# A change to a kernel

A Trainium2 kernel in Tile for eight cores. Each change is traced through the code before it is run; then its result is given, and at the end why.

## The inputs

From the reference program:

~~~python
kernel_name = 'mk_recurrent_d1_jaxref_r4_18858b'
~~~

The reference program's inputs, by name, type and shape, before any split over the cores:

~~~text
L0_attn_X: bfloat16 [2, 1024, 512]
L0_attn_W_in: bfloat16 [1536, 512]
L0_attn_b_in: bfloat16 [1536]
L0_attn_W_out: bfloat16 [512, 512]
L0_attn_b_out: bfloat16 [512]
L0_ffn_gate_w: bfloat16 [512, 1536]
L0_ffn_up_w: bfloat16 [512, 1536]
L0_ffn_down_w: bfloat16 [1536, 512]
L0_ffn_gate_scale: bfloat16 [1536]
L0_ffn_up_scale: bfloat16 [1536]
L0_ffn_down_scale: bfloat16 [512]
~~~

## The kernel

This version passes the check below.

~~~python
from contextlib import ExitStack
import numpy as np
import ml_dtypes
import concourse.bass as bass
import concourse.tile as tile
from concourse import mybir
from concourse.libnrt import PhysicalAddress, logical_to_physical_core_id
from concourse.masks import make_identity
from concourse.replica_groups import CoreAddress, get_dma_mask_from_physical
A = mybir.AluOpType
AF = mybir.ActivationFunctionType
DT = mybir.dt
BF, F32, F16, I16 = DT.bfloat16, DT.float32, DT.float16, DT.int16
GROUPS = [list(range(8))]
NI = 12
CH = 256
LOG_ONE = float(2.0**-8 * (1 + 2.0**-13))
RND = float(1.5 * 2.0**30)
def input_shard_spec():
    eight = ("core_a", "core_b", "hbm")
    return {
        "L0_attn_X": ("core_a", ("core_b", "hbm"), None),
        "L0_attn_W_out": (eight, None),
        "L0_ffn_down_w": (None, eight),
    }
def _tables():
    inv = 1.0 / 10000.0 ** (np.arange(0, 256, 2, dtype=np.float32) / np.float32(256))
    fr = np.arange(1024, dtype=np.float32)[:, None] * inv.astype(np.float32)[None, :]
    cos, sin = np.cos(fr), np.sin(fr)
    c4, s4 = cos.reshape(1024, 4, 1, 32), sin.reshape(1024, 4, 1, 32)
    tok = np.concatenate(
        [
            np.concatenate([c4, c4], axis=2).reshape(1024, 256),
            np.concatenate([-s4, s4], axis=2).reshape(1024, 256),
        ],
        axis=1,
    )
    tok = np.concatenate([tok, tok], axis=0)
    tr = np.stack(
        [
            np.concatenate([cos[j * 256 : j * 256 + 256].T, sin[j * 256 : j * 256 + 256].T], axis=1)
            for j in (0, 1, 2, 3, 0, 1, 2, 3)
        ]
    )
    mask = np.zeros((8, 128, 8, 4), np.float32)
    for r in range(8):
        mask[r, :, (r // 4) * 4 : (r // 4) * 4 + 4, :] = 1.0
    mask = mask.reshape(8, 128, 32)
    return tok.astype(ml_dtypes.bfloat16), tr.astype(ml_dtypes.bfloat16), mask
def kernel(tc: tile.TileContext, ins: dict, outs: list) -> None:
    nc = tc.nc
    V, S, G, T = nc.vector, nc.scalar, nc.gpsimd, nc.tensor
    x_in, w_in, b_in = ins["L0_attn_X"], ins["L0_attn_W_in"], ins["L0_attn_b_in"]
    w_out, b_out = ins["L0_attn_W_out"], ins["L0_attn_b_out"]
    gw, uw, dw = ins["L0_ffn_gate_w"], ins["L0_ffn_up_w"], ins["L0_ffn_down_w"]
    gs, us, ds = ins["L0_ffn_gate_scale"], ins["L0_ffn_up_scale"], ins["L0_ffn_down_scale"]
    out = outs[0]
    tab_tok, tab_tr, tab_mask = _tables()
    d_tok = nc.inline_tensor(tab_tok, name="rope_tok")
    d_tr = nc.inline_tensor(tab_tr, name="rope_tr")
    d_mask = nc.inline_tensor(tab_mask, name="group_mask")
    AC, DV, PL, PE, SP = (mybir.EngineType.Activation, mybir.EngineType.DVE, mybir.EngineType.Pool,
                          mybir.EngineType.PE, mybir.EngineType.SP)
    with (
        tc.tile_pool(name="c", bufs=1) as c,
        tc.tile_pool(name="wk", bufs=3) as wk,
        tc.tile_pool(name="w2", bufs=2) as w2,
        tc.tile_pool(name="pgu", bufs=4, space=bass.MemoryType.PSUM) as pgu,
        tc.tile_pool(name="pkv", bufs=4, space=bass.MemoryType.PSUM) as pkv,
        tc.manual_schedule(engines={AC, DV, PE, PL, SP}),
        ExitStack() as stack,
    ):
        wK = c.tile([128, 8, 4, 128], BF, name="wK")
        wQ = c.tile([128, 8, 4, 128], BF, name="wQ")
        aall = c.tile([128, 8, 4], F32, name="aall")
        allo = c.tile([128, 8, 2, 512], BF, name="allo")
        rd = [c.tile([128, 8, 6, 64], BF, name=f"rd{j}") for j in range(2)]
        cc = stack.enter_context(
            tc.collective(
                replica_groups=GROUPS,
                shared_outs=[wK[:], wQ[:], aall[:], allo[:], rd[0][:], rd[1][:]],
                sems=11,
            )
        )
        x = c.tile([128, 2, 512], BF, name="x")
        xv = x_in[0, :, :].rearrange("(m p) d -> p m d", p=128)
        nc.sync.dma_start(out=x[:, 0, :], in_=xv[:, 0, :])
        nc.scalar.dma_start(out=x[:, 1, :], in_=xv[:, 1, :])
        rg = c.tile([128, 6, 4, CH], BF, name="rg")
        ru = c.tile([128, 6, 4, CH], BF, name="ru")
        dws = c.tile([128, 12, 64], BF, name="dws")
        gv = gw[:, :].rearrange("(k p) i -> p k i", p=128)
        uv = uw[:, :].rearrange("(k p) i -> p k i", p=128)
        dv = dw[:, :].rearrange("(t p) e -> p t e", p=128)
        def load_gu(ch, q):
            sl = slice(ch * CH, ch * CH + CH)
            a = q.dma_start(out=rg[:, ch, :, :], in_=gv[:, :, sl])
            q.dma_start(out=ru[:, ch, :, :], in_=uv[:, :, sl])
            return a
        load_gu(0, nc.scalar)
        pid = nc.sync.partition_id()
        wi = c.tile([64, 3, 512], BF, name="wi")
        nc.sync.dma_start(
            out=wi[:], in_=w_in[:, :].rearrange("(t r) e -> r t e", t=3)[bass.ds(pid * 64, 64), :, :]
        )
        ident = c.tile([128, 128], BF, name="ident")
        make_identity(nc, ident[:])
        sc = c.tile([24, 128], BF, name="sc")
        rows = c.tile([1, 512], BF, name="rows")
        nc.gpsimd.dma_start(out=sc[0:12, :], in_=gs[:].rearrange("(t p) -> t p", p=128))
        nc.gpsimd.dma_start(out=sc[12:24, :], in_=us[:].rearrange("(t p) -> t p", p=128))
        nc.gpsimd.dma_start(out=rows[:], in_=b_in[0:512].unsqueeze(0))
        load_gu(1, nc.sync)
        wo = c.tile([64, 512], BF, name="wo")
        nc.sync.dma_start(out=wo[:], in_=w_out[:, :])
        load_gu(2, nc.sync)
        warm = c.tile([128, 512], BF, name="warm")
        V.memset(warm[:], 0.0)
        ones = c.tile([1, 128], BF, name="ones")
        V.memset(ones[:], 1.0)
        mhalf = c.tile([128, 2], F32, name="mhalf")
        V.memset(mhalf[:], -0.5)
        wsil = c.tile([128, 8], BF, name="wsil")
        S.activation(wsil[:], warm[:, 0:8], AF.Silu)
        def bank(shape, pool=pgu, name="gu"):
            p = pool.tile([128, 8, 128], BF, name=name)
            if shape == "bf16":
                return p
            return p[:].bitcast(F32).rearrange("p (a b) c -> p a (b c)", a=2)
        pw = bank("f32", pkv, "kv").rearrange("p a b -> p (a b)")
        def warm_up(n):
            for _ in range(n):
                T.matmul(pw, warm[:, 0:128], warm[:], start=True, stop=True)
        def q1(raw, e):
            h = raw.bitcast(F16)
            if e is S:
                S.activation(h, raw, AF.Copy, scale=LOG_ONE)
            else:
                e.tensor_scalar(h, raw, LOG_ONE, 1.0, A.mult, A.mult)
        def q2(raw):
            V.tensor_scalar(raw.bitcast(I16), raw.bitcast(I16), RND, RND, A.add, A.subtract)
        gr = [rg[:, ch, :, :].rearrange("p k c -> p (k c)") for ch in range(6)]
        ur = [ru[:, ch, :, :].rearrange("p k c -> p (k c)") for ch in range(6)]
        dr = dws[:].rearrange("p t c -> p (t c)")
        gq, uq = (t[:].bitcast(F16) for t in (rg, ru))
        dq = [t[:].bitcast(F16) for t in rd]
        st = c.tile([128, 2, 6], F32, name="st")
        mv = c.tile([128, 2, 2], F32, name="mv")
        ve = c.tile([128, 2], F32, name="ve")
        rstd = c.tile([128, 2], F32, name="rstd")
        xn = c.tile([128, 2, 512], BF, name="xn")
        xT = c.tile([128, 4, 256], BF, name="xT")
        def stats(m):
            V.bn_stats(st[:, m, :], x[:, m, :])
            V.bn_aggr(mv[:, m, :], st[:, m, :])
            V.tensor_scalar(ve[:, m : m + 1], mv[:, m, 1:2], 1e-5, None, A.add)
            G.tensor_tensor(rstd[:, m : m + 1], ve[:, m : m + 1], mhalf[:, 0:1], A.pow)
        def normalize(m):
            V.tensor_scalar(xn[:, m, :], x[:, m, :], mv[:, m, 0:1], rstd[:, m : m + 1], A.subtract, A.mult)
        def x_transpose(m):
            p = bank("bf16")
            for k in range(4):
                T.transpose(p[:, k, :], xn[:, m, k * 128 : k * 128 + 128], ident[:])
            (V.tensor_copy if m else S.copy)(xT[:, :, m * 128 : m * 128 + 128], p[:, 0:4, :])
        bkv = c.tile([128, 1024], BF, name="bkv")
        bob = c.tile([128, 512], BF, name="bob")
        dsb = c.tile([128, 512], BF, name="dsb")
        wKs = c.tile([128, 4, 128], BF, name="wKs")
        wQs = c.tile([128, 4, 128], BF, name="wQs")
        def kv_transpose():
            p = bank("bf16", pkv, "kv")
            for k in range(4):
                for t in range(2):
                    T.transpose(p[:, 2 * k + t, 0:64], wi[:, t + 1, k * 128 : k * 128 + 128], ident[0:64, 0:64])
            return S.copy(
                wKs[:].rearrange("p k (t q c) -> p (k t) q c", t=2, q=2),
                p[:, :, 0:64].rearrange("p n (c q) -> p n q c", q=2),
            )
        def qo_transpose():
            p = bank("bf16", pkv, "kv")
            for k in range(4):
                T.transpose(p[:, k, 0:64], wi[:, 0, k * 128 : k * 128 + 128], ident[0:64, 0:64])
                o0 = (k // 2) * 256 + k % 2
                T.transpose(p[:, 4 + k, 0:64], wo[:, o0 : o0 + 255 : 2], ident[0:64, 0:64])
            return p
        def qo_copy(p):
            S.copy(
                wQs[:, :, 0:64].rearrange("p k (q c) -> p k q c", q=2),
                p[:, 0:4, 0:64].rearrange("p k (c q) -> p k q c", q=2),
            )
            return S.copy(wQs[:, :, 64:128], p[:, 4:8, 0:64])
        def share(dst, src, sem, pattern):
            inc = cc.remote_dma_broadcast_einops(dst[:], src[:], remote_sem=cc.sems[sem], repeat=pattern)
            return lambda: cc.wait_inc(cc.sems[sem], inc, acquire=[dst[:]])
        def load_behind(load, ins):
            tc.add_manual_dep(
                load.ins, ins.ins.name,
                mybir.DependencyInfo(mybir.DependencyClass.Sync, mybir.DependencyReason.DATA),
                reason="loads behind the broadcast",
            )
        warm_up(9)
        stats(0)
        stats(1)
        normalize(0)
        q1(gr[0], V)
        q1(ur[0], S)
        normalize(1)
        x_transpose(0)
        sent_kv = kv_transpose()
        q2(gr[0])
        x_transpose(1)
        warm_up(2)
        q2(ur[0])
        wait_kv = share(wK, wKs, 6, "R p k c -> S p R k c")
        p = bank("bf16", pkv, "kv")
        T.transpose(p[:, 0, 0:24], sc[:], ident[0:24, 0:24])
        scol = c.tile([128, 24], F32, name="scol")
        V.tensor_scalar(scol[:], p[:, 0, 0:24], 256.0, None, A.mult)
        bq = c.tile([128, 4], F32, name="bq")
        def bias_q():
            p = bank("f32", pkv, "kv")
            for b in range(4):
                o0 = (b // 2) * 256 + b % 2
                T.matmul(p[:, 0, b : b + 1], rows[:, o0 : o0 + 255 : 2], ones[:, 0:1], start=True, stop=True)
            S.copy(bq[:], p[:, 0, 0:4])
        hT = c.tile([128, NI, 256], BF, name="hT")
        def gate_up(i):
            p = bank("f32")
            for j, w in enumerate((gq, uq)):
                o = i % 2 * 128
                for k in range(4):
                    T.matmul(p[:, j, :], w[:, i // 2, k, o : o + 128], xT[:, k, :], start=(k == 0), stop=(k == 3))
            sl = wk.tile([128, 256], BF, name="sil")
            S.activation(sl[:], p[:, 0, :], AF.Silu, scale=scol[:, i : i + 1])
            if i < 4:
                return p, sl
            ub = wk.tile([128, 256], BF, name="ub")
            S.activation(ub[:], p[:, 1, :], AF.Copy, scale=scol[:, 12 + i : 13 + i])
            return ub, sl
        def fuse(i, t):
            if i < 4:
                V.scalar_tensor_tensor(hT[:, i, :], t[0][:, 1, :], scol[:, 12 + i : 13 + i], t[1][:], A.mult, A.mult)
            else:
                V.tensor_tensor(hT[:, i, :], t[0][:], t[1][:], A.mult)
        def chunk(ch, *q, mid=None):
            a = gate_up(2 * ch)
            for r in q:
                q2(r)
            fuse(2 * ch, a)
            if mid is not None:
                mid()
            b = gate_up(2 * ch + 1)
            fuse(2 * ch + 1, b)
        ctok = c.tile([128, 2, 512], BF, name="ctok")
        ctr = c.tile([128, 512], BF, name="ctr")
        msk = c.tile([128, 32], F32, name="msk")
        load_behind(nc.sync.dma_start(out=bkv[:], in_=b_in[512:1536].partition_broadcast(128)), sent_kv)
        nc.sync.dma_start(out=rg[:, 3, :, :], in_=gv[:, :, 3 * CH : 4 * CH])
        nc.sync.dma_start(out=ctok[:], in_=d_tok[bass.ds(pid * 256, 256), :].rearrange("(m p) f -> p m f", p=128))
        nc.sync.dma_start(out=dws[:], in_=dv[:, :, :])
        nc.sync.dma_start(out=ru[:, 3, :, :], in_=uv[:, :, 3 * CH : 4 * CH])
        nc.sync.dma_start(out=bob[:], in_=b_out[:].partition_broadcast(128))
        load_gu(4, nc.sync)
        q1(gr[1], G)
        q1(ur[1], V)
        hold = {}
        chunk(0, gr[1], ur[1])
        q1(gr[2], G)
        q1(ur[2], V)
        def second():
            hold["qo"] = qo_copy(qo_transpose())
        chunk(1, gr[2], ur[2], mid=second)
        wait_qo = share(wQ, wQs, 7, "R p k c -> S p R k c")
        bias_q()
        load_behind(
            nc.sync.dma_start(out=ctr[:], in_=d_tr[bass.ds(pid, 1), :, :].rearrange("o p f -> p (o f)")), hold["qo"]
        )
        nc.sync.dma_start(out=msk[:], in_=d_mask[bass.ds(pid, 1), :, :].rearrange("o p f -> p (o f)"))
        load_gu(5, nc.sync)
        q1(gr[3], G)
        xb = c.tile([128, 2, 512], BF, name="xb")
        G.tensor_tensor(xb[:, 0, :], xn[:, 0, :], bob[:], A.add)
        chunk(2)
        ssq = c.tile([128, 2], F32, name="ssq")
        P = c.tile([128, 2, 4, 128], BF, name="P")
        Vb = c.tile([128, 2, 512], BF, name="Vb")
        Kb = c.tile([128, 2, 512], BF, name="Kb")
        Kr = c.tile([128, 2, 256], BF, name="Kr")
        bk, bv = (bkv[:, o0 : o0 + 512].rearrange("p (s c q) -> p s q c", s=8, q=2) for o0 in (0, 512))
        def kv_matmul(m):
            tk = slice(m * 128, m * 128 + 128)
            banks = [bank("f32", pkv, "kv").rearrange("p a b -> p (a b)") for _ in range(2)]
            for t in range(2):
                for k in range(4):
                    T.matmul(
                        banks[t][:], xT[:, k, tk], wK[:, :, k, t * 64 : t * 64 + 64], start=(k == 0), stop=(k == 3)
                    )
            return banks
        def key(m, pk):
            V.tensor_tensor(
                Kb[:, m, :].rearrange("p (s q c) -> p s q c", s=8, q=2),
                pk[:].rearrange("p (s q c) -> p s q c", s=8, q=2), bk, A.add,
            )
            junk = w2.tile([128, 512], BF, name="junk")
            S.activation(junk[:], Kb[:, m, :], AF.Square, accum_out=ssq[:, m : m + 1])
            t1 = w2.tile([128, 256], BF, name="t1")
            t2 = w2.tile([128, 4, 2, 32], BF, name="t2")
            kr = Kb[:, m, 0:256].rearrange("p (s q c) -> p s q c", s=4, q=2)
            sn = ctok[:, m, 256:512].rearrange("p (s q c) -> p s q c", s=4, q=2)
            V.tensor_tensor(t1[:], Kb[:, m, 0:256], ctok[:, m, 0:256], A.mult)
            V.tensor_tensor(t2[:, :, 0, :], kr[:, :, 1, :], sn[:, :, 0, :], A.mult)
            V.tensor_tensor(t2[:, :, 1, :], kr[:, :, 0, :], sn[:, :, 1, :], A.mult)
            return t1, t2
        def value(m, pv, t):
            V.tensor_tensor(
                Vb[:, m, :].rearrange("p (s q c) -> p s q c", s=8, q=2),
                pv[:].rearrange("p (s q c) -> p s q c", s=8, q=2), bv, A.add,
            )
            V.tensor_tensor(Kr[:, m, :], t[0][:], t[1][:].rearrange("p s q c -> p (s q c)"), A.add)
            for h, src in ((1, Kb[:, m, 256:512]), (0, Kr[:, m, :])):
                V.tensor_tensor(
                    P[:, m, 2 * h : 2 * h + 2, :].rearrange("p q (s c) -> p q s c", s=4),
                    src.rearrange("p (s q c) -> p q s c", s=4, q=2),
                    Vb[:, m, h * 256 : h * 256 + 256].rearrange("p (s q c) -> p q s c", s=4, q=2),
                    A.mult,
                )
        wait_kv()
        kv0 = kv_matmul(0)
        t0 = key(0, kv0[0])
        q1(ur[3], V)
        q2(gr[3])
        q2(ur[3])
        q1(dr, V)
        q2(dr)
        value(0, kv0[1], t0)
        kv1 = kv_matmul(1)
        q1(gr[4], G)
        q1(ur[4], S)
        wait_rd = []
        for j in range(2):
            src = dws[:, j * 6 : j * 6 + 6, :]
            inc = cc.remote_dma_broadcast_einops(rd[j][:], src, remote_sem=cc.sems[9 + j], repeat="R p t c -> S p R t c")
            wait_rd.append(inc)
        G.tensor_tensor(xb[:, 1, :], xn[:, 1, :], bob[:], A.add)
        wq = c.tile([128, 4, 4, 128], BF, name="wq")
        wait_qo()
        for b in range(4):
            s0, q0 = (b // 2) * 4, (b % 2) * 32
            G.tensor_copy(
                wq[:, b, :, :].rearrange("p k (s c) -> p k s c", s=4),
                wQ[:, s0 : s0 + 4, :, q0 : q0 + 32].rearrange("p s k c -> p k s c"),
            )
        q2(gr[4])
        q2(ur[4])
        a6 = gate_up(6)
        t1_ = key(1, kv1[0])
        fuse(6, a6)
        a7 = gate_up(7)
        value(1, kv1[1], t1_)
        rnb = c.tile([128, 2], BF, name="rnb")
        V.tensor_scalar(ssq[:], ssq[:], 1e-24, None, A.max)
        G.tensor_tensor(rnb[:], ssq[:], mhalf[:], A.pow)
        q1(gr[5], G)
        fuse(7, a7)
        acp = c.tile([128, 4], F32, name="acp")
        def a_partial():
            pa = bank("f32", pkv, "kv").rearrange("p a b -> p (a b)")
            for b in range(4):
                for m in range(2):
                    T.matmul(pa[:, b : b + 1], P[:, m, b, :], rnb[:, m : m + 1], start=(m == 0), stop=(m == 1))
            hold["acp"] = S.copy(acp[:], pa[:, 0:4])
            hold["aall"] = share(aall, acp, 8, "R p f -> S p R f")
        q1(ur[5], V)
        q2(ur[5])
        chunk(4)
        q2(gr[5])
        qT = c.tile([128, 2, 256], BF, name="qT")
        qb = c.tile([128, 4, 256], BF, name="qb")
        for b in range(4):
            pq = bank("f32")
            for k in range(4):
                T.matmul(pq[:, 0, :], wq[:, b, k, :], xT[:, k, :], start=(k == 0), stop=(k == 3))
            S.activation(qb[:, b, :], pq[:, 0, :], AF.Identity, bias=bq[:, b : b + 1])
            if b == 1:
                a_partial()
        load_behind(nc.sync.dma_start(out=dsb[:], in_=ds[:].partition_broadcast(128)), hold["acp"])
        cosT, sinT = ctr[:, 0:256], ctr[:, 256:512]
        u = [w2.tile([128, 256], BF, name=f"u{j}") for j in range(4)]
        V.tensor_tensor(u[0][:], qb[:, 0, :], cosT, A.mult)
        V.tensor_tensor(u[3][:], qb[:, 0, :], sinT, A.mult)
        V.tensor_tensor(u[1][:], qb[:, 1, :], sinT, A.mult)
        V.tensor_tensor(u[2][:], qb[:, 1, :], cosT, A.mult)
        V.tensor_tensor(qT[:, 0, :], u[0][:], u[1][:], A.subtract)
        V.tensor_tensor(qT[:, 1, :], u[2][:], u[3][:], A.add)
        am = c.tile([128, 32], F32, name="am")
        acol = c.tile([128, 4], F32, name="acol")
        aq = c.tile([128, 4, 256], BF, name="aq")
        chunk(5)
        for j in range(2):
            cc.wait_inc(cc.sems[9 + j], wait_rd[j], acquire=[rd[j][:]])
        hold["aall"]()
        V.tensor_tensor(am[:], aall[:].rearrange("p r c -> p (r c)"), msk[:], A.mult)
        V.tensor_reduce(acol[:], am[:].rearrange("p (r c) -> p c r", r=8), mybir.AxisListType.X, A.add)
        for b in range(4):
            V.tensor_scalar(
                aq[:, b, :], (qT if b < 2 else qb)[:, b, :], acol[:, b : b + 1], None, A.mult
            )
        g = c.tile([128, 2, 512], BF, name="g")
        sx = c.tile([128, 2, 512], BF, name="sx")
        o = c.tile([128, 2, 512], BF, name="o")
        def down(m, lo, hi):
            F = bank("f32", pkv, "kv").rearrange("p a b -> p (a b)")
            for i in range(NI):
                T.matmul(
                    F[:, lo:hi], hT[:, i, m * 128 : m * 128 + 128], dq[i // 6][:, lo // 64 : hi // 64, i % 6, :],
                    start=(i == 0), stop=(i == NI - 1),
                )
            return F
        def project(m):
            s = bank("f32", pkv, "kv").rearrange("p a b -> p (a b)")
            for b in range(4):
                T.matmul(
                    s[:], aq[:, b, m * 128 : m * 128 + 128], wQ[:, :, b, 64:128], start=(b == 0), stop=(b == 3)
                )
            return s
        def finish(m, F, lo, hi):
            y = w2.tile([128, 512], F32, name="y")
            V.scalar_tensor_tensor(y[:, lo:hi], F[:, lo:hi], 256.0, dsb[:, lo:hi], A.mult, A.mult)
            S.activation(g[:, m, lo:hi], y[:, lo:hi], AF.Silu)
            t = w2.tile([128, 512], BF, name="xg")
            V.tensor_tensor(t[:, lo:hi], sx[:, m, lo:hi], g[:, m, lo:hi], A.mult)
            V.tensor_tensor(o[:, m, lo:hi], t[:, lo:hi], x[:, m, lo:hi], A.add)
        parts = [(m, lo, lo + 256) for m in range(2) for lo in (0, 256)]
        for m, lo, hi in parts:
            F = down(m, lo, hi)
            if lo == 0:
                s = project(m)
                V.tensor_tensor(sx[:, m, :], s[:], xb[:, m, :], A.add)
            finish(m, F, lo, hi)
        near, far = (1, 4), (4, 8)
        def slot(j, is_far):
            return j if j < 2 else 2 * j - 2 + is_far
        ov = out[:, :, :].rearrange("b s d -> (b s) d").rearrange("(r m p) d -> p r m d", r=8, p=128)
        for arm in tc.SwitchCoreId([mybir.EngineType.Pool, mybir.EngineType.SP], n=128):
            rank = arm.logical % 8
            if rank:
                root = logical_to_physical_core_id(arm.logical - rank, 0)
                to = CoreAddress.from_physical(root)
                mask = get_dma_mask_from_physical(arm.pa.phys, root)
                for j, (m, lo, hi) in enumerate(parts):
                    cc.remote_dma(
                        allo[:, rank, m, lo:hi], o[:, m, lo:hi], remote_sem=cc.sems[slot(j, rank >= 4)],
                        pid=to.pnc, routing_id=to.rid, dma_engine_mask=mask,
                    )
            else:
                cc.wait_entry_barrier(synchronizes=[])
                for j, (m, lo, hi) in enumerate(parts):
                    nc.sync.dma_start(out=ov[:, 0, m, lo:hi], in_=o[:, m, lo:hi])
                    for f, (r0, r1) in enumerate((near, far) if j > 1 else ((1, 8),)):
                        inc = 0
                        for r in range(r0, r1):
                            peer = logical_to_physical_core_id(arm.logical + r, 0)
                            inc += bin(get_dma_mask_from_physical(peer, arm.pa.phys)).count("1")
                        cc.wait_inc(cc.sems[slot(j, f)], inc, acquire=[allo[:, r0:r1, m, lo:hi]])
                        nc.sync.dma_start(out=ov[:, r0:r1, m, lo:hi], in_=allo[:, r0:r1, m, lo:hi])
~~~

## The check

Each version is built for the chip and then run in the instruction-level simulator with its race detector on. The run must end, and the outputs must be finite and agree with the reference within bounds. A version can fail by a data race, a semaphore race, a deadlock, NaN or inf, wrong values, a read of memory that it has not written, or a refusal by the build. The simulator fills memory that was never written with NaN and refuses most reads of bytes that still belong to an earlier tile. Tile gives a tile its slot at its first write; tiles of one tag take their slots in the order in which the code first writes them, while other ready work may be reordered; a deadlock over slots is found when the kernel is built.

## Change 1, to the kernel above

~~~diff
--- before.py
+++ after.py
@@ -21,7 +21,7 @@
     return {
         "L0_attn_X": ("core_a", ("core_b", "hbm"), None),
         "L0_attn_W_out": (eight, None),
-        "L0_ffn_down_w": (None, eight),
+        "L0_ffn_down_w": ("core_a", ("core_b", "hbm")),
     }
 def _tables():
     inv = 1.0 / 10000.0 ** (np.arange(0, 256, 2, dtype=np.float32) / np.float32(256))
@@ -74,7 +74,7 @@
         wQ = c.tile([128, 8, 4, 128], BF, name="wQ")
         aall = c.tile([128, 8, 4], F32, name="aall")
         allo = c.tile([128, 8, 2, 512], BF, name="allo")
-        rd = [c.tile([128, 8, 6, 64], BF, name=f"rd{j}") for j in range(2)]
+        rd = [c.tile([128, 8, 3, 128], BF, name=f"rd{j}") for j in range(2)]
         cc = stack.enter_context(
             tc.collective(
                 replica_groups=GROUPS,
@@ -88,7 +88,7 @@
         nc.scalar.dma_start(out=x[:, 1, :], in_=xv[:, 1, :])
         rg = c.tile([128, 6, 4, CH], BF, name="rg")
         ru = c.tile([128, 6, 4, CH], BF, name="ru")
-        dws = c.tile([128, 12, 64], BF, name="dws")
+        dws = c.tile([128, 6, 128], BF, name="dws")
         gv = gw[:, :].rearrange("(k p) i -> p k i", p=128)
         uv = uw[:, :].rearrange("(k p) i -> p k i", p=128)
         dv = dw[:, :].rearrange("(t p) e -> p t e", p=128)
@@ -259,7 +259,6 @@
         nc.sync.dma_start(out=ctok[:], in_=d_tok[bass.ds(pid * 256, 256), :].rearrange("(m p) f -> p m f", p=128))
         nc.sync.dma_start(out=dws[:], in_=dv[:, :, :])
         nc.sync.dma_start(out=ru[:, 3, :, :], in_=uv[:, :, 3 * CH : 4 * CH])
-        nc.sync.dma_start(out=bob[:], in_=b_out[:].partition_broadcast(128))
         load_gu(4, nc.sync)
         q1(gr[1], G)
         q1(ur[1], V)
@@ -272,14 +271,12 @@
         chunk(1, gr[2], ur[2], mid=second)
         wait_qo = share(wQ, wQs, 7, "R p k c -> S p R k c")
         bias_q()
-        load_behind(
-            nc.sync.dma_start(out=ctr[:], in_=d_tr[bass.ds(pid, 1), :, :].rearrange("o p f -> p (o f)")), hold["qo"]
-        )
+        load_behind(load_gu(5, nc.sync), hold["qo"])
+        nc.sync.dma_start(out=ctr[:], in_=d_tr[bass.ds(pid, 1), :, :].rearrange("o p f -> p (o f)"))
         nc.sync.dma_start(out=msk[:], in_=d_mask[bass.ds(pid, 1), :, :].rearrange("o p f -> p (o f)"))
-        load_gu(5, nc.sync)
+        nc.sync.dma_start(out=bob[:], in_=b_out[:].partition_broadcast(128))
         q1(gr[3], G)
         xb = c.tile([128, 2, 512], BF, name="xb")
-        G.tensor_tensor(xb[:, 0, :], xn[:, 0, :], bob[:], A.add)
         chunk(2)
         ssq = c.tile([128, 2], F32, name="ssq")
         P = c.tile([128, 2, 4, 128], BF, name="P")
@@ -338,18 +335,11 @@
         q1(ur[4], S)
         wait_rd = []
         for j in range(2):
-            src = dws[:, j * 6 : j * 6 + 6, :]
+            src = dws[:, j * 3 : j * 3 + 3, :]
             inc = cc.remote_dma_broadcast_einops(rd[j][:], src, remote_sem=cc.sems[9 + j], repeat="R p t c -> S p R t c")
             wait_rd.append(inc)
-        G.tensor_tensor(xb[:, 1, :], xn[:, 1, :], bob[:], A.add)
-        wq = c.tile([128, 4, 4, 128], BF, name="wq")
         wait_qo()
-        for b in range(4):
-            s0, q0 = (b // 2) * 4, (b % 2) * 32
-            G.tensor_copy(
-                wq[:, b, :, :].rearrange("p k (s c) -> p k s c", s=4),
-                wQ[:, s0 : s0 + 4, :, q0 : q0 + 32].rearrange("p s k c -> p k s c"),
-            )
+        q1(gr[5], G)
         q2(gr[4])
         q2(ur[4])
         a6 = gate_up(6)
@@ -360,7 +350,6 @@
         rnb = c.tile([128, 2], BF, name="rnb")
         V.tensor_scalar(ssq[:], ssq[:], 1e-24, None, A.max)
         G.tensor_tensor(rnb[:], ssq[:], mhalf[:], A.pow)
-        q1(gr[5], G)
         fuse(7, a7)
         acp = c.tile([128, 4], F32, name="acp")
         def a_partial():
@@ -378,12 +367,17 @@
         qb = c.tile([128, 4, 256], BF, name="qb")
         for b in range(4):
             pq = bank("f32")
+            s0, q0 = (b // 2) * 4, (b % 2) * 32
             for k in range(4):
-                T.matmul(pq[:, 0, :], wq[:, b, k, :], xT[:, k, :], start=(k == 0), stop=(k == 3))
+                T.matmul(
+                    pq[:, 0, :], wQ[:, s0 : s0 + 4, k, q0 : q0 + 32], xT[:, k, :], start=(k == 0), stop=(k == 3)
+                )
             S.activation(qb[:, b, :], pq[:, 0, :], AF.Identity, bias=bq[:, b : b + 1])
             if b == 1:
                 a_partial()
         load_behind(nc.sync.dma_start(out=dsb[:], in_=ds[:].partition_broadcast(128)), hold["acp"])
+        for m in range(2):
+            G.tensor_tensor(xb[:, m, :], xn[:, m, :], bob[:], A.add)
         cosT, sinT = ctr[:, 0:256], ctr[:, 256:512]
         u = [w2.tile([128, 256], BF, name=f"u{j}") for j in range(4)]
         V.tensor_tensor(u[0][:], qb[:, 0, :], cosT, A.mult)
@@ -410,10 +404,11 @@
         o = c.tile([128, 2, 512], BF, name="o")
         def down(m, lo, hi):
             F = bank("f32", pkv, "kv").rearrange("p a b -> p (a b)")
-            for i in range(NI):
+            for n, i in enumerate((0, 1, 2, 6, 7, 8, 3, 4, 5, 9, 10, 11)):
+                r0 = i // 6 * 4 + lo // 128
                 T.matmul(
-                    F[:, lo:hi], hT[:, i, m * 128 : m * 128 + 128], dq[i // 6][:, lo // 64 : hi // 64, i % 6, :],
-                    start=(i == 0), stop=(i == NI - 1),
+                    F[:, lo:hi], hT[:, i, m * 128 : m * 128 + 128], dq[n // 6][:, r0 : r0 + 2, i % 3, :],
+                    start=(n == 0), stop=(n == NI - 1),
                 )
             return F
         def project(m):
~~~

### Trace

1. Hunks, in order.
- Spec: `L0_ffn_down_w` goes from columns split in eight to rows split by `core_a` and columns split by (`core_b`, `hbm`).
- `rd`: `[128, 8, 6, 64]` becomes `[128, 8, 3, 128]`.
- `dws`: `[128, 12, 64]` becomes `[128, 6, 128]`.
- The early `bob` load is removed.
- After `bias_q()`: `load_gu(5, nc.sync)` moves up and carries the dependency on `hold["qo"]`; `ctr` loses it; `bob` is loaded last. The early `xb` half is removed.
- Broadcast source: `j * 3 : j * 3 + 3`. `wq`, its four Pool copies and the second `xb` half go; `q1(gr[5], G)` moves up to just after `wait_qo()`, and its old place is emptied.
- Query matmuls read `wQ` directly as stationary operand; both `xb` adds now follow the `dsb` load.
- `down`: permuted `i`, new `rd` indices.

2. Shard shape. The old view had 12 row blocks of 128 and 64 columns, so the full weight is 1536 by 512. Two row parts and four column parts give 768 by 128. `dv` with `p=128` is then `[128, 6, 128]`, matching `dws`. Each partition holds 768 elements before and after, so `dr = dws[:].rearrange("p t c -> p (t c)")` still covers every element, and `q1(dr, V)`, `q2(dr)` convert all of them.

3. Which rank holds which part? The input `X` uses the same two axes for batch and sequence. The output view `"(r m p) d -> p r m d"` and the mask built with `r // 4` both put `core_a` in the high part of the rank. So rank R holds rows from `(R // 4) * 768` and columns from `(R % 4) * 128`. The numbering is fixed by lines already relied on for `X`.

4. Broadcast. For j = 0 the source is blocks 0 to 2, for j = 1 blocks 3 to 5; each is `[128, 3, 128]`, 384 elements per partition. Pattern `"R p t c -> S p R t c"` gives a destination of `[128, 8, 3, 128]`, which is `rd[j]`. The bytes equal the old 6 × 64 elements. Semaphores 9 and 10 keep one broadcast each, and the wait uses the returned `inc`, so no count is hard-coded.

5. `down`, by hand. `rd[j][p, R, t, c]` holds global row block `(R // 4) * 6 + j * 3 + t`.
- n = 0, i = 0: `dq[0]`, r0 = lo // 128, t = 0. Block 0.
- n = 3, i = 6: `dq[0]`, r0 = 4 + lo // 128, t = 0. Ranks 4 to 7 give block 6.
- n = 6, i = 3: `dq[1]`, r0 = lo // 128, t = 0. Block 0 + 3 + 0 = 3.
- n = 11, i = 11: `dq[1]`, r0 = 4 + lo // 128, t = 2. Block 6 + 3 + 2 = 11.
For lo = 256, r0 ends in 2 and ranks 2 and 3 cover columns 256 to 511. The right operand is 2 × 128 = 256 columns against `F[:, lo:hi]`, 256 columns. The twelve values of i are each used once, with `start` at n = 0 and `stop` at n = 11. The sum is the same up to fp32 order.

6. Are all `hT` slices written before the permuted order reads block 6 second-half values early? `chunk(5)` fuses blocks 10 and 11 before `down` is called, and both `rd` waits stand ahead of it, so every reader follows its writer.

7. Query matmul operand. The old copy put `wQ[:, s0 + s, k, q0 + c]` at column `s * 32 + c` of `wq[:, b, k]`. The new left operand `wQ[:, s0 : s0 + 4, k, q0 : q0 + 32]` walks s then c: 4 × 32 = 128 columns, the same order. For b = 3: s0 = 4, q0 = 32, so ranks 4 to 7 and columns 32 to 63, inside the Q half 0 to 63. Bias `bq[:, b]` keeps its meaning.

8. Is a two-level stationary pattern legal? Its steps are 512 elements (4 × 128) and 1. The Trainium skill on SBUF says a compute operand takes its partitions from dim 0 and that later dims are element steps along the partition; it lists TensorE's stationary operand among reads measured with such a later step. 512 fits the 16-bit step field, and every element stays in the tensor's row of 4096. The Trainium skill's column-step range for fast weight load is stated for a single step; it does not say how a two-level pattern is handled there. This is a small residual build risk.

9. Is `wQ` landed when TensorE reads it? `wait_qo()` waits on semaphore 7 with `acquire=[dst[:]]` and stands before `a6 = gate_up(6)`, well ahead of the query loop. The removed Pool copies were the first readers after that acquire, and the copies carried its ordering to TensorE. Now TensorE depends on the acquire directly, in the form `wait_kv()` then `kv_matmul(0)` has for `wK`. The acquire names the whole tile, so the slice is covered.

10. Moved loads. `load_gu` returns `a`, the `rg` DMA, so `load.ins` exists. `hold["qo"]` is set inside `second`, run in `chunk(1)`, before use. The dependency reaches back to a ScalarE copy that stands behind the transposes of `wi` and `wo`, both loaded earlier on SP. Nothing ahead of that copy needs chunk 5. No cycle. `ctr` and `msk` are read only later, in the rotary products and in `am`, and their data dependencies remain.

11. `bob` and `xb`. `bob` is written by the DMA after `msk`; both readers are now the two Pool adds after the query loop. `xb` is first read by `V.tensor_tensor(sx[:, m, :], s[:], xb[:, m, :], A.add)` in the last part. Writer precedes reader for both.

12. Pool order: `q1(gr[4], G)`, the broadcasts, `q1(gr[5], G)`, the `rnb` power, the `aall` broadcast, then the adds. `q1(gr[5], G)` needs `rg` chunk 5, queued on SP behind the qo copy, which does not need a later Pool instruction. `q2(gr[5])` comes after `chunk(4)`, and `chunk(5)` later still. Could a peer be held? Its shares on semaphores 6, 7, 9 and 10 are all issued before this point, and `aall` needs only `rnb`, behind a load that will complete. This does not block.

13. Space and PSUM. `wq` frees 4096 bytes per partition; `rd` and `dws` keep their sizes. The `gu` and `kv` bank sequence is unaltered: each `pq` is still evacuated by one activation, and `F` and `s` keep their order.

14. Weighing. The layout change is matched on all four sides: shard, source slice, destination, and reader. The riskiest new access is TensorE reading `wQ` through a 4 × 32 stationary pattern; `acquire=[dst[:]]` in `wait_qo()` orders it, and its later dims stay in the row. The remaining doubt is a builder limit on that pattern. The forecast is that the check passes.

Verdict before the run: it passes the check (chance of passing: 87 in 100).

### Result

The version was refused by the build.

~~~text
AssertionError: matmul: the stationary operand (lhsT) lowers to [[4096, 128], [512, 4], [1, 32]], which must be a [K, M] pattern with exactly one free dimension (got 3 dims including the partition dim); slice or rearrange lhsT so its free dims merge (the compiler back end: "RHS AP can only have one free dimension")
~~~

## Trying a fix

The message gives the lowered stationary operand: partition step 4096 with count 128, then [512, 4] and [1, 32]. `wQ` is `[128, 8, 4, 128]`, so a rank step is 4 × 128 = 512 elements, while `q0 : q0 + 32` takes only 32 elements at step 1. Since 512 differs from 32, the two free dimensions cannot merge. The changed query matmul with `wQ[:, s0 : s0 + 4, k, q0 : q0 + 32]` set this off; step 8 checked step sizes, not the number of free dimensions. The repair must supply 128 evenly spaced columns. Gathering them into `wq` does so; a different slice of this `wQ` cannot. `project` and `down` use their multi-level slices as moving operands, and `kv_matmul` takes its `wK` slice likewise, so none repeats the slip.

~~~diff
--- before.py
+++ after.py
@@ -341,4 +341,11 @@
         wait_qo()
         q1(gr[5], G)
+        wq = c.tile([128, 4, 4, 128], BF, name="wq")
+        for b in range(4):
+            s0, q0 = (b // 2) * 4, (b % 2) * 32
+            G.tensor_copy(
+                wq[:, b, :, :].rearrange("p k (s c) -> p k s c", s=4),
+                wQ[:, s0 : s0 + 4, :, q0 : q0 + 32].rearrange("p s k c -> p k s c"),
+            )
         q2(gr[4])
         q2(ur[4])
@@ -368,9 +375,6 @@
         for b in range(4):
             pq = bank("f32")
-            s0, q0 = (b // 2) * 4, (b % 2) * 32
             for k in range(4):
-                T.matmul(
-                    pq[:, 0, :], wQ[:, s0 : s0 + 4, k, q0 : q0 + 32], xT[:, k, :], start=(k == 0), stop=(k == 3)
-                )
+                T.matmul(pq[:, 0, :], wq[:, b, k, :], xT[:, k, :], start=(k == 0), stop=(k == 3))
             S.activation(qb[:, b, :], pq[:, 0, :], AF.Identity, bias=bq[:, b : b + 1])
             if b == 1:
~~~

Each `wq[:, b, k, :]` has one free dimension of 128 elements at step 1, with the columns in the order s then c. The copies follow `wait_qo()` and the moved `q1(gr[5], G)`, and their input needs no later Pool work. `wq` takes 4096 bytes per partition, as in the passing kernel. The new row-and-column split, `down` order and moved loads stay; the refused build had not yet tested them in the simulator, which is the main remaining risk. Chance of passing: 88 in 100.

The patched version passed the check.

The run confirms that a single-free-dimension operand lets the program build and pass, moved loads and new `down` order included; it was not on a chip. The patch cures the fault but gives up the direct read of `wQ`. Two phrases in the cause go too far: "must supply 128 evenly spaced columns" (four 32-column matmuls into separate output partitions are an untested alternative) and "not the number of free dimensions" (step 8 did ask about "a two-level stationary pattern").

## Why change 1 failed

The deciding rule comes from the build's message: the stationary operand must be a `[K, M]` pattern with exactly one free dimension. In the original kernel the four Pool copies packed the 32-column pieces of four ranks side by side, so that each `wq[:, b, k, :]` was one contiguous run. Change 1 removed that packing. The rule does not cover the moving operand, which is why `project` may still read `wQ` across ranks.

On a chip. The build refuses this version, so no program exists and nothing reaches a chip.

The trace in hindsight. Step 8 went wrong. It asked "Is a two-level stationary pattern legal?", had the steps, and then rested on "every element stays in the tensor's row of 4096", leaving only "a small residual build risk". That shows that the addresses are in bounds, not that the stationary operand may have two free dimensions. The SBUF measurements it leaned on concern a later step of one whole row, and they settle nothing about how many free dimensions the build accepts.

The printed code gave a warning: the passing matmuls use stationary slices with a single free dimension, while the two-dimensional `wK[:, :, k, ...]` stands in the moving place. Step 7 checked that the column order survived the removal of the copies, not that the packing did.

Step 9 also says that `wait_qo()` "waits on semaphore 7". `cc.wait_inc` only declares the count here, and later accesses of the buffers in `acquire=` wait for it, so the orderings that steps 6 and 9 conclude still hold. The patched version relies on this too: its Pool copies read `wQ` after that declaration.

Two smaller slips did not decide the result. Step 5 gives only ranks 2 and 3 for lo = 256, but for i from 6 on r0 is 6 and the ranks are 6 and 7. Step 12 says that `aall` needs only `rnb`, but its source `acp` is also computed from `P`.

To carry over. When a change deletes a packing copy and feeds its source straight to a matmul, write out the stationary operand's [step, count] pairs and check that its free dimensions merge into one; in-bounds addresses and the right column order do not settle that.
